# A change to a kernel

A Trainium2 kernel in raw Bass. Each change is traced through the code before it is run; then its result is given, and at the end why.

## The inputs

From the reference program:

~~~python
kernel_name = 'mk_flamingo_gated_d2_seqx_r8_9b3e4b'
~~~

The reference program's inputs, by name, type and shape:

~~~text
x: float32 [16, 128, 256]
ctx_2048: float32 [16, 128, 256]
mask_BxS2_if1: int32 [16, 128]
g_xattn: float32 [2]
g_ffn: float32 [2]
L0_xattn_ln_w: float32 [256]
L0_xattn_ln_b: float32 [256]
L0_xattn_wq: float32 [2048, 256]
L0_xattn_wq_scale: float32 []
L0_xattn_q_in_scale: float32 [256]
L0_xattn_wqx: float32 [2048, 256]
L0_xattn_wqx_scale: float32 []
L0_xattn_qx_in_scale: float32 [256]
L0_xattn_wk: float32 [1024, 256]
L0_xattn_wk_scale: float32 []
L0_xattn_k_in_scale: float32 [256]
L0_xattn_wv: float32 [1024, 256]
L0_xattn_wv_scale: float32 []
L0_xattn_v_in_scale: float32 [256]
L0_xattn_w_kv_x: float32 [2048, 256]
L0_xattn_qln_w: float32 [128]
L0_xattn_qln_b: float32 [128]
L0_xattn_kln_w: float32 [128]
L0_xattn_kln_b: float32 [128]
L0_xattn_qxln_w: float32 [128]
L0_xattn_qxln_b: float32 [128]
L0_xattn_kxln_w: float32 [128]
L0_xattn_kxln_b: float32 [128]
L0_xattn_wproj: float32 [256, 4096]
L0_xattn_proj_w_scale: float32 []
L0_xattn_proj_in_scale: float32 []
L0_xattn_proj_smooth: float32 [4096]
L0_ffn_gate_w: float32 [704, 256]
L0_ffn_up_w: float32 [704, 256]
L0_ffn_down_w: float32 [256, 704]
L0_ffn_gate_s: float32 [704]
L0_ffn_up_s: float32 [704]
L0_ffn_down_s: float32 [256]
L1_xattn_w_q: float32 [256, 256]
L1_xattn_w_k: float32 [64, 256]
L1_xattn_w_v: float32 [64, 256]
L1_xattn_w_o: float32 [256, 256]
L1_xattn_b_o: float32 [256]
L1_ffn_w_gate: float32 [256, 8]
L1_ffn_w1: float32 [8, 256, 1024]
L1_ffn_w2: float32 [8, 1024, 256]
~~~

## The kernel

This version passes the check below. Parts that the changes do not touch are left out, as marked.

~~~python
from contextlib import ExitStack
import numpy as np
import concourse.bass as bass
from concourse import mybir
F32 = mybir.dt.float32
FR = mybir.dt.float32r
BF16 = mybir.dt.bfloat16
I32 = mybir.dt.int32
U32 = mybir.dt.uint32
U16 = mybir.dt.uint16
ALU = mybir.AluOpType
ACT = mybir.ActivationFunctionType
AX = mybir.AxisListType.X
NB = 16
S = 128
# ... lines 16 to 36 left out
    at, n = {}, 0
    for name in SMALL:
        at[name] = n
# ... lines 40 to 44 left out
    def up(self):
        self.n += 1
        return self.sem, 1
    def at(self):
        return self.sem, self.n
def build(nc, x, xctxT, maskT, maskrow, small, wqT, wqxT, wkT, wvT, wkvT, smooth, wprojT, gateT, upT, downT, downs,
# ... lines 51 to 53 left out
    with ctx:
# ... lines 55 to 64 left out
        PA = psum("PA", [128, 1024])
# ... lines 66 to 77 left out
        identb = sb("identb", [128, 128], BF16)
# ... lines 79 to 88 left out
        half = sb("half", [128, 14])
# ... lines 90 to 97 left out
        acs, vs, ps = Steps(s_act), Steps(s_dve), Steps(s_pool)
# ... lines 99 to 105 left out
        def root_input(v, bs):
            r = slice(bs[0], bs[-1] + 1)
            moments(v, xr, bs)
            v.tensor_scalar(rt[:, 0, r], mv[:, r, 1], EPS, None, ALU.add).then_inc(s_lguess, 1)
        def root_power(p, count, bs):
            r = slice(bs[0], bs[-1] + 1)
            p.wait_ge(s_lguess, count)
            p.tensor_tensor(rt[:, 1, r], rt[:, 0, r], half[:, 0:len(bs)], ALU.pow).then_inc(s_lroot, 1)
        def scaled(v, src, dst, bs, signal=None):
            for b in bs:
                i = v.tensor_scalar(dst(b), src(b), mv[:, b, 0:1], rt[:, 1, b:b + 1], ALU.subtract, ALU.mult)
# ... lines 117 to 121 left out
        s_small, s_ident, s_identb, s_th, s_cx = (sem(n) for n in ("small", "ident", "identb", "th", "cx"))
# ... lines 123 to 157 left out
        WV0 = sb("WV0", [128, 2, 256])
        PH = [sb("PH0", [128, 4, H], FR), PH1]
        PLo = [sb("PLo0", [128, 4, H], FR), PLo1]
        RSM = [sb(f"RSM{i}", [128, 2, 2, 128]) for i in range(2)]
        RSV = sb("RSV", [128, 2, 128])
        wm = sb("wm", [128, 2, 7])
# ... lines 164 to 185 left out
        s_rsm = [sem("rsm0"), sem("rsm1")]
        s_w, s_w1, s_wsc, s_wmean, s_wcen, s_wh, s_wl, s_w3, s_ph, s_pl = (
            sem(n) for n in ("w", "w1", "wsc", "wmean", "wcen", "wh", "wl", "w3", "ph", "pl"))
        s_rsv = sem("rsv")
# ... lines 190 to 198 left out
            sem(n) for n in ("S", "mx", "ST", "ex", "LO", "y0", "ys", "rb", "T2", "rt", "C", "add"))
# ... lines 200 to 216 left out
        def raws(g):
            return WR[:], PPP[:] if g == 0 else WR[:]
# ... lines 219 to 232 left out
        def sp_weights(sp, g, c):
            rows_ = slice(128 * c, 128 * c + 128)
# ... lines 235 to 244 left out
            for w, c0, m, o in parts:
                sp.dma_start(raws(g)[c][:, c0:c0 + m], w[rows_, o:o + m]).then_inc(s_w1 if g == 0 and c else s_w, 16)
            if g == 0:
                sp.dma_start(WV0[:, c], wvT[rows_, 0:256]).then_inc(s_w1 if c else s_w, 16)
        def sp_values_smooth(sp, g):
            if g == 0:
                sp.wait_ge(s_sr, 32)
            else:
                sp.wait_ge(s_wcen, 2 * max(g - 2, 0) + 2)
            g_ = g + 1 if g else 0
            sp.dma_start(RSV[:], rsm_d[0:1, 256 * g_:256 * g_ + 512].rearrange("a (g j d) -> a g j d", g=2, j=2)[
                :, :, 0, :].broadcast_to([128, 2, 128])).then_inc(s_rsv, 16)
# ... lines 257 to 266 left out
        def sp_store_values(sp, i):
            g, b = divmod(i, NB)
            bs = slice(S * b, S * b + S)
# ... lines 270 to 295 left out
        def sp_smooth(sp, g):
# ... lines 297 to 300 left out
            for part in range(2):
                r0 = 2048 * part + 256 * g
                sp.dma_start(RSM[g % 2][:, :, 1 - part, :],
                             rsm_d[0:1, r0:r0 + 256].rearrange("a (j d) -> a j d", j=2).broadcast_to([128, 2, 128])).then_inc(
                                 s_rsm[g % 2], 16)
# ... lines 306 to 366 left out
        def pe_first_values(pe, i):
# ... lines 368 to 375 left out
            for c in range(2):
                t = pe.matmul(B2[:, 256:512], xv_[:, c, S * b:S * b + S], WV0[:, c, :], start=c == 0, stop=c == 1)
            t.then_inc(s_v0, 1)
        def pe_proj(pe, i):
            g, b = divmod(i, NB)
            wh, wl = WH[g % 2], WL[g % 2]
            bs = slice(S * b, S * b + S)
# ... lines 383 to 448 left out
        def pe_shifted(pe, i):
# ... lines 450 to 454 left out
            for h in range(4):
                t = pe.matmul(SS[:, 128 * h:128 * h + 128], m[:, h:h + 1].broadcast_to([128, 128]), negib[:],
# ... lines 457 to 469 left out
        def pe_turn(pe, i):
# ... lines 471 to 473 left out
            for h in range(4):
                t = pe.transpose(PT[:, 128 * h:128 * h + 128], RB[i % 2][:, 128 * h:128 * h + 128], identb[:])
            t.then_inc(s_T2, 1)
        def pe_outproj(pe, i):
# ... lines 478 to 481 left out
            for n, w in enumerate((PH[g % 2], PLo[g % 2])):
# ... lines 483 to 539 left out
        def act_weights_scale(a, c):
            raw = raws(0)[c]
            a.wait_ge(*ready_w(0, c))
            for s0, s1, k in ((0, 256, 0), (256, 512, 1), (768, 1024, 2)):
                a.activation(raw[:, s0:s1], raw[:, s0:s1], ACT.Copy, scale=csc[:, k, c:c + 1])
            a.activation(WV0[:, c], WV0[:, c], ACT.Copy, scale=csc[:, 3, c:c + 1]).then_inc(s_wsc, 1)
        def act_weights_upper(a, g, c):
            a.wait_ge(s_wcen, 2 * g + c + 1)
            if g > 1 and c == 0:
                a.wait_ge(s_proj, 16 * (g - 2) + 16)
            n = width(g)
            a.activation(WH[g % 2][:, c, 0:n], raws(g)[c][:, 0:n], ACT.Copy).then_inc(s_wh, 1)
# ... lines 552 to 569 left out
                                 B2[:, 0:384].rearrange("p (n t) -> p n t", t=128)[:, ::2, :], ACT.Identity, bias=col("kb"),
                                 scale=col("kw"))
            t.then_inc(s_evk, 1)
        def act_scale_keys(a, i):
            j, h = divmod(i, 2)
            if h == 0:
                a.wait_ge(s_rstd, j + 1)
            for k in range(4, heads(i // NB)):
                q = QN[i % 4][:, 128 * k:128 * k + 128]
                t = a.activation(q, q, ACT.Copy, scale=yy[j % 2][:, h, k:k + 1])
            t.then_inc(s_mulk, 1)
        def act_expo(a, i):
            a.wait_ge(s_ST, i + 1)
            a.activation(PP[i % 2], SS[:], ACT.Exp, scale=SC0).then_inc(s_ex, 1)
        def act_turned(a, i):
            a.wait_ge(s_T2, i + 1)
            a.activation(RT[:], PT, ACT.Copy).then_inc(s_rt, 1)
        def act_copy_square(a, i):
            q = QN[i % 4]
            a.wait_ge(s_proja, i + 1)
            a.activation(q[:, 0:512], PA[:, 0:512], ACT.Copy)
            if i:
                a.wait_ge(s_red, i)
            a.activation(SQ[:, 0:512], PA[:, 0:512], ACT.Square).then_inc(s_sqa, 1)
            g, b = divmod(i, NB)
            if g == 0:
                a.wait_ge(s_v0, i + 1)
                a.activation(V[i % 7][:, 1, 0:128], B2[:, 256:384], ACT.Copy)
                if i >= 2:
                    a.wait_ge(s_vs[i % 2], stored(0, b - 2))
                a.activation(VST[i % 2][:, 0:128], B2[:, 384:512], ACT.Copy).then_inc(s_vb, 1)
            a.wait_ge(s_proj, i + 1)
            n = 128 * heads(g) - 512
            a.activation(q[:, 512:512 + n], PA[:, 640:640 + n], ACT.Copy)
            a.activation(SQ[:, 512:512 + n], PA[:, 640:640 + n], ACT.Square).then_inc(s_sqb, 1)
            if set_of(g) == "v":
                a.wait_ge(s_vs[i % 2], stored((g + 1) // 2, b - 2))
                a.activation(VST[i % 2][:], PA[:, 768:1024], ACT.Copy)
            a.activation(V[i % 7][:, 0, 0:128], PA[:, 512:640], ACT.Copy).then_inc(s_vev, 1)
        def act_turn_z(a, q4):
            for c, bank in ((0, B1), (1, B2)):
                a.wait_ge(s_tz, 2 * q4 + c + 1)
                a.activation(XF[:, c, 512 * q4:512 * q4 + 512], bank[:], ACT.Copy).then_inc(s_xf, 1)
        def act_attention_0(a):
            a.dma_start(sm[:], small).then_inc(s_small, 16)
            a.dma_start(SR, smooth.rearrange("a (c d) -> (a c) d", d=256)).then_inc(s_sr, 16)
            a.wait_ge(s_small, 16)
            a.activation(th[:], sm[:, AT["gx0"]:AT["gx0"] + 4], ACT.Tanh).then_inc(s_th, 1)
            act_context(a, 0)
            a.wait_ge(s_sc, 1)
            act_weights_scale(a, 0)
            act_weights_scale(a, 1)
            act_quad_turned(a, 0)
            for k in range(8):
                act_quad_scale(a, 0, k)
                if k in (1, 2):
                    act_weights_upper(a, 0, k - 1)
                if k == 3:
                    act_context(a, 1)
            act_quad_turned(a, 1)
            for n in range(N + 9):
                if quad_at(n):
                    q4, k = quad_at(n)
                    act_quad_scale(a, q4, k)
                    act_quad_scale(a, q4, k + 1)
                if 0 <= n - 4 < N:
                    act_evac(a, n - 4)
                if 0 <= n - 5 < N:
                    act_expo(a, n - 5)
                if 0 <= n - 7 < N:
                    act_turned(a, n - 7)
                if 0 <= n - 3 < N:
                    act_scale_keys(a, n - 3)
                if n < N:
                    act_copy_square(a, n)
                if n == 1:
                    act_weights_proj(a, 0)
                for at_, g in weight_steps(n):
                    if at_ == W_SPLIT0 or at_ == W_SPLIT1:
                        act_weights_upper(a, g, at_ == W_SPLIT1)
                    if at_ == W_PROJ:
                        act_weights_proj(a, g)
                if n < 12 and 1 <= n % 4 <= 2:
                    act_context(a, 2 * (n // 4 + 1) + n % 4 - 1)
                if n in (3, 7):
                    act_quad_turned(a, 2 if n == 3 else 3)
                if n in (N + 6, N + 7):
                    act_parts(a, n - N - 6)
                if N + 5 <= n < N + 8:
                    act_turn_z(a, n - N - 5)
                if n == N + 4:
                    act_gate_up_parts(a)
        def dve_quad_round(v, q4, n):
            i = 8 * q4 + n
            y, m, s_ = QY[i % 3], QM[i % 2], QS[i % 2]
            v.wait_ge(s_qm, i + 1)
            if i >= 2:
                v.wait_ge(s_q, i - 1)
            v.scalar_tensor_tensor(out=s_[:], in0=m[:], scalar=QMIN, in1=y[:], op0=ALU.max, op1=ALU.add).then_inc(*vs.up())
            v.wait_ge(*vs.at())
            v.scalar_tensor_tensor(out=s_[:], in0=m[:], scalar=QMIN, in1=s_[:], op0=ALU.max, op1=ALU.subtract).then_inc(s_qs, 1)
        def dve_variances(v, q4):
            v.wait_ge(s_x[q4], 16)
            moments(v, xr, quads[q4])
            r = slice(4 * q4, 4 * q4 + 4)
            v.tensor_scalar(rt[:, 0, r], mv[:, r, 1], 1.0 + EPS, EPS * EPS, ALU.mult, ALU.add).then_inc(s_lguess, 1)
        def dve_normalised(v, q4):
            v.wait_ge(s_lroot, q4 + 1)
            scaled(v, xr, z_of, quads[q4], s_zv)
        def dve_weights_centre(v, g, c):
            i = 2 * g + c
            v.wait_ge(s_wsc, i + 1)
            if i >= 2:
                v.wait_ge(s_wcen, i - 1)
            for h, n in ((0, 4), (5, heads(g) - 4)):
                w_ = raws(g)[c][:, 128 * h:128 * h + 128 * n].rearrange("p (h d) -> p h d", d=128)
                m = wm[:, c, min(h, 4):min(h, 4) + n]
                v.tensor_reduce(m, w_, AX, ALU.add).then_inc(*vs.up())
                v.wait_ge(*vs.at())
                v.tensor_scalar(m, m, 1.0 / 128, None, ALU.mult).then_inc(s_wmean, 1)
        def dve_weights_lower(v, c):
            v.wait_ge(s_wh, c + 1)
            v.tensor_tensor(WL[0][:, c], raws(0)[c], WH[0][:, c], ALU.subtract).then_inc(s_wl, 1)
# ... lines 693 to 695 left out
        def dve_add(v, i):
            b = i % NB
            v.wait_ge(s_C, i + 1)
            v.scalar_tensor_tensor(out=X[:, b, :], in0=PC[:, 0:256], scalar=cx[:, 0:1], in1=X[:, b, :], op0=ALU.mult,
# ... lines 700 to 706 left out
        def dve_mul(v, i):
            j, h = divmod(i, 2)
            y, q = yy[j % 2], QN[i % 4][:].rearrange("p (h d) -> p h d", d=128)
            if h == 0:
                v.wait_ge(s_rstd, j + 1)
            v.tensor_tensor(q[:, 0:4], q[:, 0:4], y[:, h, 0:4].unsqueeze(2).broadcast_to([128, 4, 128]),
                            ALU.mult).then_inc(s_mul, 1)
        def dve_values_scaled(v, i):
            v.wait_ge(s_vev, i + 1)
            if i >= NB:
                v.wait_ge(s_ld[i % 2], 16 * ((i - NB) // 2 + 1))
            if i >= 4:
                v.wait_ge(s_LO, i - 3)
            v.tensor_tensor(VR1[i % 4][:, :, 0:128], V[i % 7][:, :, 0:128], RSM[i // NB % 2][:, 1], ALU.mult).then_inc(s_vq, 1)
        def dve_quant(v, i):
            o = PO[:, :, 0:258].rearrange("p z (j d) -> p z j d", d=129)
            v.wait_ge(s_LO, i + 1)
            v.reciprocal(RL[:].rearrange("p (z j) -> p z j", z=2), o[:, :, :, 128]).then_inc(*vs.up())
            v.wait_ge(*vs.at())
            v.tensor_tensor(Y[:].rearrange("p (z j d) -> p z j d", z=2, j=2), o[:, :, :, 0:128],
                            RL[:].rearrange("p (z j) -> p z j", z=2).unsqueeze(3).broadcast_to([128, 2, 2, 128]),
                            ALU.mult).then_inc(s_y0, 1)
            v.wait_ge(s_y0, i + 1)
            v.tensor_scalar(Y[:], Y[:], QMAX, -QMAX, ALU.min, ALU.max).then_inc(*vs.up())
            v.wait_ge(*vs.at())
            if i:
                v.wait_ge(s_rb, i)
            v.tensor_scalar(M[:].bitcast(U16), Y[:].bitcast(U16), 0x7FFF, None, ALU.bitwise_and).then_inc(*vs.up())
            v.wait_ge(*vs.at())
            v.tensor_scalar(M[:], M[:], QMIN, None, ALU.max).then_inc(*vs.up())
            v.wait_ge(*vs.at())
            v.scalar_tensor_tensor(out=YS[:], in0=Y[:], scalar=1.0 / TWO20, in1=M[:], op0=ALU.mult, op1=ALU.add).then_inc(s_ys, 1)
        def dve_attention_0(v):
            v.wait_ge(s_ident, 1)
            v.tensor_copy(identb[:], identf[:]).then_inc(s_identb, 1)
            v.tensor_scalar(negib[:], identf[:], -1.0, None, ALU.mult).then_inc(s_identb, 1)
            v.wait_ge(s_small, 16)
            v.tensor_tensor(cx[:], col("pws"), col("pis"), ALU.mult).then_inc(*vs.up())
            v.wait_ge(*vs.at())
            v.wait_ge(s_th, 1)
            v.tensor_tensor(cx[:], cx[:], th[:, 0:1], ALU.mult).then_inc(s_cx, 1)
            for k in range(4):
                v.reciprocal(scq[:, k, :], sm[:, AT[kinds[k]]:AT[kinds[k]] + 2]).then_inc(*vs.up())
            v.wait_ge(*vs.at())
            for k in range(4):
                v.tensor_scalar(scn[:, k, :], scq[:, k, :], -1.0, None, ALU.mult).then_inc(*vs.up())
                v.tensor_scalar(csc[:, k, :], sm[:, AT[kinds[k]]:AT[kinds[k]] + 2], col(scales[k]), None, ALU.mult)
            v.wait_ge(*vs.at())
            v.tensor_scalar(scq[:], scq[:], TWO20, None, ALU.mult).then_inc(s_sc, 1)
            v.wait_ge(s_sr, 16)
            v.reciprocal(SRR, SR).then_inc(*vs.up())
            v.wait_ge(*vs.at())
            v.tensor_tensor(SRR[:, 128:256], SRR[:, 128:256], SR[:, 0:128], ALU.mult).then_inc(s_srv, 1)
            dve_variances(v, 0)
            dve_normalised(v, 0)
            dve_weights_centre(v, 0, 0)
            dve_weights_centre(v, 0, 1)
            dve_variances(v, 1)
            for k in range(8):
                dve_quad_round(v, 0, k)
                if k in (1, 2):
                    dve_weights_lower(v, k - 1)
                if k == 5:
                    dve_normalised(v, 1)
            dve_variances(v, 2)
            dve_variances(v, 3)
            for n in range(N + 9):
                if 0 <= n - 5 < N:
                    dve_maximum(v, n - 5)
                if 0 <= n - 8 < N:
                    dve_add(v, n - 8)
                if 0 <= n - 1 < N:
                    dve_reduce(v, n - 1)
                if 0 <= n - 3 < N:
                    dve_mul(v, n - 3)
                if quad_at(n):
                    q4, k = quad_at(n)
                    dve_quad_round(v, q4, k)
                    dve_quad_round(v, q4, k + 1)
                if 0 <= n - 6 < N:
                    dve_quant(v, n - 6)
                if 0 <= n - 2 < N:
                    dve_values_scaled(v, n - 2)
                for at_, g in weight_steps(n):
                    if at_ == W_CENTRE0 or at_ == W_CENTRE1:
                        dve_weights_centre(v, g, at_ == W_CENTRE1)
                if n in (0, 2):
                    dve_normalised(v, 2 + n // 2)
                if n == N + 5:
                    dve_gate_parts(v)
                for q4 in range(3):
                    last = N - NB + 4 * q4 + 3
                    if n == last + 8:
                        v.wait_ge(s_add, last + 1)
                        root_input(v, range(4 * q4, 4 * q4 + 4))
                    if n == last + 9:
                        v.wait_ge(s_lroot, q4 + 5)
                        scaled(v, xr, z_of, range(4 * q4, 4 * q4 + 4), s_lnorm)
        def pool_quad_round(p, q4, n):
            k, c = divmod(n, 2)
            i = 8 * q4 + n
            ts = slice(512 * q4, 512 * q4 + 512)
            dst = XQ[:, k, c, ts] if k < 2 else XK[2 * (q4 % 2) + k - 2][:, c, :]
            if q4 >= 2 and n == 4:
                p.wait_ge(s_proj, 4 * q4 - 4)
                p.wait_ge(s_xs[q4 % 2], 32)
            p.wait_ge(s_qs, i + 1)
            if n == 0:
                p.wait_ge(s_lnt, 2 * q4 + 2)
            p.tensor_scalar(dst, QS[i % 2][:], 448.0, -448.0, ALU.min, ALU.max).then_inc(s_q, 1)
        def pool_context(p, i):
            q4, c = divmod(i, 2)
            ts = slice(512 * q4, 512 * q4 + 512)
            p.wait_ge(s_ch, i + 1)
            p.tensor_tensor(CL[:, c, ts], CR[:], CH[:, c, ts], ALU.subtract).then_inc(s_ctx, 1)
        def pool_weights_scale(p, g, c):
            raw = raws(g)[c]
            p.wait_ge(*ready_w(g, c))
            scaled_ = [(0, 256, 0), (256, 512, 1)]
            if set_of(g):
                scaled_.append((768, 1024, 2 if set_of(g) == "k" else 3))
            for s0, s1, k in scaled_:
                t = p.tensor_scalar(raw[:, s0:s1], raw[:, s0:s1], csc[:, k, c:c + 1], None, ALU.mult)
            t.then_inc(s_wsc, 1)
        def pool_weights_centre(p, g, c):
            i = 2 * g + c
            p.wait_ge(s_wsc, i + 1)
            if c == 0:
                p.wait_ge(s_rsm[g % 2], 32 * (g // 2 + 1))
            raw = raws(g)[c]
            p.tensor_tensor(raw[:, 512:640], raw[:, 512:640], RSM[g % 2][:, 0, 0], ALU.mult)
            if g == 0 or set_of(g) == "v":
                w_ = (raw[:, 768:1024] if g else WV0[:, c]).rearrange("p (g d) -> p g d", g=2)
                p.wait_ge(s_rsv, 16 * ((g + 1) // 2 + 1))
                p.tensor_tensor(w_, w_, RSV[:], ALU.mult)
            for n_, (h, n) in enumerate(((0, 4), (5, heads(g) - 4))):
                w_ = raw[:, 128 * h:128 * h + 128 * n].rearrange("p (h d) -> p h d", d=128)
                m = wm[:, c, min(h, 4):min(h, 4) + n]
                p.wait_ge(s_wmean, 2 * i + n_ + 1)
                t = p.tensor_tensor(w_, w_, m.unsqueeze(2).broadcast_to([128, n, 128]), ALU.subtract)
            t.then_inc(s_wcen, 1)
        def pool_weights_lower(p, g, c):
            p.wait_ge(s_wh, 2 * g + c + 1)
            n = width(g)
            p.tensor_tensor(WL[g % 2][:, c, 0:n], raws(g)[c][:, 0:n], WH[g % 2][:, c, 0:n], ALU.subtract).then_inc(s_wl, 1)
        def pool_weights_proj(p, g):
            p.wait_ge(s_ph, g + 1)
            p.tensor_tensor(PLo[g % 2][:].rearrange("p c n -> p (c n)"), WR[:], PH[g % 2][:].rearrange("p c n -> p (c n)"),
                            ALU.subtract).then_inc(s_pl, 1)
        def pool_rstd(p, i):
            j, h = divmod(i, 2)
            if h:
                n = heads(i // NB)
                v_ = vv[j % 2][:, :, 0:n]
                p.wait_ge(s_red, 2 * j + 2)
                p.tensor_scalar(v_, v_, 1.0 / 128, EPS, ALU.mult, ALU.add).then_inc(*ps.up())
                p.wait_ge(*ps.at())
                p.tensor_tensor(yy[j % 2][:, :, 0:n], v_, half[:, 0:2 * n].rearrange("p (h k) -> p h k", h=2),
                                ALU.pow).then_inc(s_rstd, 1)
        def pool_rounded(p, i):
            p.wait_ge(s_ys, i + 1)
            p.tensor_tensor(RB[i % 2][:], YS[:], M[:], ALU.subtract).then_inc(s_rb, 1)
        def pool_quad_root(p, q4):
            p.wait_ge(s_lguess, q4 + 1)
            p.tensor_tensor(rt[:, 1, 4 * q4:4 * q4 + 4], rt[:, 0, 4 * q4:4 * q4 + 4], half[:, 0:4], ALU.pow).then_inc(s_lroot, 1)
        def pool_attention_0(p):
            p.memset(identf[:], 0.0).then_inc(*ps.up())
            p.wait_ge(*ps.at())
            p.affine_select(out=identf[:], in_=identf[:], compare_op=ALU.not_equal, fill=1.0, base=0, pattern=[[-1, 128]],
                            channel_multiplier=1).then_inc(s_ident, 1)
            p.memset(half[:], -0.5).then_inc(*ps.up())
            p.wait_ge(*ps.at())
            for v_ in V + VR1:
                p.memset(v_[:, :, 128:129], 1.0 / TWO20).then_inc(*ps.up())
            p.wait_ge(*ps.at())
            pool_quad_root(p, 0)
            pool_context(p, 0)
            pool_weights_centre(p, 0, 0)
            pool_weights_centre(p, 0, 1)
            pool_quad_root(p, 1)
            for k in range(8):
                pool_quad_round(p, 0, k)
                if k == 3:
                    pool_context(p, 1)
            pool_quad_root(p, 2)
            pool_quad_root(p, 3)
            for n in range(N + 9):
                if 0 <= n - 1 < N:
                    pool_rstd(p, n - 1)
                if quad_at(n):
                    q4, k = quad_at(n)
                    pool_quad_round(p, q4, k)
                    pool_quad_round(p, q4, k + 1)
                if 0 <= n - 6 < N:
                    pool_rounded(p, n - 6)
                if n == 1:
                    pool_weights_proj(p, 0)
                for at_, g in weight_steps(n):
                    if at_ == W_SCALE0 or at_ == W_SCALE1:
                        pool_weights_scale(p, g, at_ == W_SCALE1)
                    if at_ == W_CENTRE0 or at_ == W_CENTRE1:
                        pool_weights_centre(p, g, at_ == W_CENTRE1)
                    if at_ == W_SPLIT0 or at_ == W_SPLIT1:
                        pool_weights_lower(p, g, at_ == W_SPLIT1)
                    if at_ == W_PROJ:
                        pool_weights_proj(p, g)
                if n < 12 and 1 <= n % 4 <= 2:
                    pool_context(p, 2 * (n // 4 + 1) + n % 4 - 1)
                for q4 in range(3):
                    if n == N - NB + 4 * q4 + 11:
                        root_power(p, q4 + 5, range(4 * q4, 4 * q4 + 4))
        att0.close()
        sb = sbt(ctx)
        LG = sb("LG", [128, NB, E])
        tri = sb("tri", [128, 128], BF16)
        onesb = sb("onesb", [128, 128], BF16)
        order = sb("order", [128, E])
        pcol = sb("pcol", [128, 1])
        bcol = sb("bcol", [128, NB])
        spare = sb("spare", [128, E, 2])
        zrow = nc.dram_tensor("zrow", [NT, 2 * H], F32, kind="Internal").ap()
        kv_stack = ExitStack()
        sb = sbt(kv_stack)
        K6 = sb("K6", [128, G, NT], BF16)
        VS = sb("VS", [128, NB, G, 9])
        ones1 = sb("ones1", [128, 128], BF16)
        MS = sb("MS", [128, NB, 128], BF16)
        mcf = sb("mcf", [128, NB])
        BO = sb("BO", [128, H])
        qsc = nc.dram_tensor("qsc", [3, H, NT], BF16, kind="Internal").ap()
        ksc = nc.dram_tensor("ksc", [3, 64, NT], BF16, kind="Internal").ap()
        QPART = (0, 0, 1, 0, 2, 1)
        KPART = (0, 1, 0, 2, 0, 1)
        NP = len(QPART)
        ffn0 = ExitStack()
        sb = sbt(ffn0)
        WQ = sb("WQ", [128, 2, H])
        T16 = sb("T16", [128, 4096])
# ... lines 945 to 966 left out
        bank = {0: (SS, POa), 1: (POb, PC)}
# ... lines 968 to 983 left out
        def sp_feed_forward_0(sp):
            sp.wait_ge(s_proj, N - NB)
            for n, w in enumerate((gateT, upT)):
# ... lines 987 to 996 left out
            sp.dma_start(DS[:], downs.broadcast_to([128, H])).then_inc(s_fd, 16)
            sp.dma_start(WQ[:], w1q.rearrange("(c p) n -> p c n", p=128)).then_inc(s_wq, 16)
            sp.dma_start(mrow, maskrow.broadcast_to([128, NT])).then_inc(s_row, 16)
            sp.dma_start(mcol[:], maskT).then_inc(s_row, 16)
            sp.dma_start(BO[:], bo.broadcast_to([128, H])).then_inc(s_row, 16)
# ... lines 1002 to 1011 left out
            for half in range(2):
                sp.dma_start(K6[64 * half + 48:64 * half + 49, :, :].rearrange("o g (b t) -> o (g b) t", t=128),
                             ones1[:]).then_inc(s_kg, 16)
                for z in range(NP):
                    r0 = 64 * half + 8 * z
                    sp.dma_start(K6[r0:r0 + 8, :, :], ksc[KPART[z]].rearrange("(g d) t -> d g t", d=8)).then_inc(s_kg, 16)
        def pe_gate_up(pe, q4, n):
# ... lines 1019 to 1025 left out
            for w, ps_, done, ready in zip((0, 1), bank[i % 2], (s_gate, s_up), (s_gl0, s_gl1)):
                if i == 0:
                    pe.wait_ge(ready, 1)
                for c in range(2):
                    for z, (a, b) in enumerate(((GH, XH[q4]), (GL, XH[q4]), (GH, XL[q4]))):
# ... lines 1031 to 1075 left out
        def pe_query_turn(pe, q4):
# ... lines 1077 to 1085 left out
            for c, ps_ in enumerate(turn_banks(q4)):
# ... lines 1087 to 1089 left out
        def pe_query_proj(pe, q4):
# ... lines 1091 to 1093 left out
            for ti, ps_ in enumerate(proj_banks(q4)):
# ... lines 1095 to 1114 left out
        def act_parts(a, q4):
            q = slice(512 * q4, 512 * q4 + 512)
# ... lines 1117 to 1152 left out
        def act_query_turn(a, q4):
            for c, ps_ in enumerate(turn_banks(q4)):
# ... lines 1155 to 1185 left out
        def dve_parts(v, q4):
            q = slice(512 * q4, 512 * q4 + 512)
            v.wait_ge(s_xh, q4 + 1)
            v.tensor_tensor(XL[q4][:], XF[:, :, q], XH[q4][:], ALU.subtract).then_inc(s_xld, 1)
        def dve_gate_parts(v):
            v.wait_ge(s_LO, N)
            v.wait_ge(s_gh, 1)
            v.tensor_tensor(GL[:, 0], GR[:, 0], GH[:, 0], ALU.subtract).then_inc(s_gl0, 1)
        def dve_hidden(v, q4, n):
# ... lines 1195 to 1200 left out
            v.scalar_tensor_tensor(out=HD[q4 % 2][0:m, n, :], in0=bank[i % 2][1][0:m, :],
                                   scalar=sm[0:m, AT["up_s"] + n:AT["up_s"] + n + 1], in1=SG[i % 2][0:m, :], op0=ALU.mult,
                                   op1=ALU.mult).then_inc(s_hd, 1)
        def dve_keys_values(v, q4):
# ... lines 1205 to 1208 left out
            v.tensor_tensor(RK, PAh[0][0:64, :], ks[:, 0, :], ALU.subtract).then_inc(s_kr, 1)
            v.wait_ge(s_ka, 2 * q4 + 2)
            v.tensor_tensor(ks[:, 2, :], RK, ks[:, 1, :], ALU.subtract).then_inc(s_kl, 1)
        def dve_down_weights(v):
            v.wait_ge(s_fd, 48)
            v.tensor_scalar(DS[:], DS[:], th[:, 2:3], None, ALU.mult).then_inc(*vs.up())
            v.wait_ge(*vs.at())
            v.tensor_tensor(DW[:, 0:5, :], DW[:, 0:5, :], DS[:].unsqueeze(1).broadcast_to([128, 5, H]), ALU.mult)
            v.tensor_tensor(DW[0:64, 5, :], DW[0:64, 5, :], DS[0:64, :], ALU.mult).then_inc(s_dw, 1)
        def dve_mask_row(v):
# ... lines 1219 to 1221 left out
            v.tensor_scalar(mrf, mrf, 0.0, NEG, ALU.is_equal, ALU.mult).then_inc(*vs.up())
        def dve_masks(v):
            v.wait_ge(*vs.at())
            v.wait_ge(s_caus, 1)
            v.tensor_tensor(MS[:], mrf.rearrange("p (b m) -> p b m", m=128),
                            caus[:].unsqueeze(1).broadcast_to([128, NB, 128]), ALU.add).then_inc(*vs.up())
            v.tensor_copy(mcf[:], mcol[:]).then_inc(*vs.up())
            v.wait_ge(*vs.at())
            v.tensor_scalar(mcf[:], mcf[:], 0.0, NEG, ALU.is_equal, ALU.mult)
            v.tensor_scalar(BO[:], BO[:], th[:, 1:2], None, ALU.mult).then_inc(s_mask, 1)
# ... lines 1232 to 1244 left out
        def dve_layer_variance(v, q4):
            r = slice(4 * q4, 4 * q4 + 4)
# ... lines 1247 to 1251 left out
        def dve_query_proj(v, q4):
            qs = QS2[q4 % 2]
            for ti in range(2):
                v.wait_ge(s_qpa, 4 * q4 + 2 * ti + 1)
                v.tensor_tensor(RQ[ti], proj_banks(q4)[ti], qs[:, ti, 0, :], ALU.subtract).then_inc(s_qr, 1)
                v.wait_ge(s_qpa, 4 * q4 + 2 * ti + 2)
                v.tensor_tensor(qs[:, ti, 2, :], RQ[ti], qs[:, ti, 1, :], ALU.subtract).then_inc(s_ql, 1)
# ... lines 1259 to 1292 left out
        def pool_parts(p, q4):
            q = slice(512 * q4, 512 * q4 + 512)
            p.wait_ge(s_xh, q4 + 1)
            p.tensor_tensor(XL[q4][:], XF[:, :, q], XH[q4][:], ALU.subtract).then_inc(s_xlp, 1)
        def pool_layer_root(p, layer, q4):
            root_power(p, layer_root_count(layer, q4), range(4 * q4, 4 * q4 + 4))
        def pool_feed_forward_0(p):
            p.wait_ge(s_LO, N)
            p.wait_ge(s_gh, 2)
            p.tensor_tensor(GL[:, 1], GR[:, 1], GH[:, 1], ALU.subtract).then_inc(s_gl1, 1)
# ... lines 1303 to 1307 left out
            p.memset(caus[:], 0.0).then_inc(*ps.up())
            p.wait_ge(*ps.at())
# ... lines 1310 to 1320 left out
            for v1 in V1:
                p.memset(v1[:], 0.0).then_inc(*ps.up())
# ... lines 1323 to 1359 left out
        def raw_bank(i, half):
            return PAh[half] if i < 8 else (B2[:], PAh[0], PAh[1])[(2 * (i - 8) + half) % 3]
        def maxima_read(i, half):
            return N + 2 * i + half + 1
# ... lines 1364 to 1370 left out
        def heads_at(i):
            b, d = divmod(i, 4)
            return b, 2 * d, slice(128 * b, 128 * b + 128)
        def of_block(b):
            return b // 4, slice(128 * (b % 4), 128 * (b % 4) + 128)
        def of_slots(p1):
            return p1[:].rearrange("p (h x n) -> p x h n", h=2, n=128)
        def sp_next_row(sp, b, part):
            bs = slice(128 * b, 128 * b + 128)
# ... lines 1380 to 1386 left out
        def sp_next_rows(sp, k):
            sp.wait_ge(s_lnorm, next_count(next_bs[k][-1]))
            for b in next_bs[k]:
                sp.dma_start(zrow[128 * b:128 * b + 128, 0:H], z_of(b)).then_inc(s_zr, 16)
            bs = slice(next_bs[k][0], next_bs[k][-1] + 1)
            sp.dma_start(zrow.rearrange("(b p) h -> p b h", p=128)[:, bs, H:2 * H], X[:, bs, :]).then_inc(s_zr, 16)
            sp.dma_start(out.rearrange("b p h -> p b h")[:, bs, :], X[:, bs, :]).then_inc(s_out, 16)
        def sp_maxima(sp, b):
            sp.wait_ge(s_mte, b + 1)
            for half in range(2):
                sp.dma_start(Q6[64 * half + 48:64 * half + 49, of_block(b)[0], :, of_block(b)[1]],
                             MT[b % 2][16 * half:16 * half + 16, :]).then_inc(s_mr[b % 2], 16)
        def sp_queries(sp, q4, half):
            if half == 0:
                sp.wait_ge(s_qst[q4], 32)
            for z in range(NP):
                r0 = 64 * half + 8 * z
                src = qsc[QPART[z]].rearrange("(a h d) t -> h d a t", h=2, d=8)[half]
                sp.dma_start(Q6[r0:r0 + 8, q4, :, :], src[:, :, 512 * q4:512 * q4 + 512]).then_inc(
                    s_qg[q4], 16)
        def sp_attention_1(sp):
            sp.wait_ge(s_hd, 12)
            for half in range(2):
                sp_queries(sp, 0, half)
            sp.wait_ge(s_hd, 24)
            for half in range(2):
                sp_queries(sp, 1, half)
            for n in range(LAST):
                b = every(n, 4, 5, NB)
                if b is not None:
                    sp_maxima(sp, b)
                    if b in (2, 3, 8, 9):
                        sp_queries(sp, 2 + b // 8, b % 2)
                if n == 8:
                    sp.wait_ge(s_down, 16)
                    sp.dma_start(WO[:], w1o.rearrange("(c p) n -> p c n", p=128)).then_inc(s_wog, 16)
                    sp.dma_start(WG[:], wgate.rearrange("(c p) n -> p c n", p=128)).then_inc(s_wog, 16)
                for k in range(2):
                    if 0 <= n - 12 * k - 42 < 12:
                        sp_next_row(sp, 4 * k + (n - 12 * k - 42) // 3, (n - 12 * k - 42) % 3)
            sp_load_w(sp, 0)
            for k in range(2, 5):
                sp_next_rows(sp, k)
        def pe_raw(pe, i):
            b, g0, tok_ = heads_at(i)
            if i == 0:
                pe.wait_ge(s_qr, 4)
                pe.wait_ge(s_mask, 1)
                pe.wait_ge(s_kg, 16 * 2 * (NP + 1))
            elif i < 8:
                pe.wait_ge(s_mx, maxima_read(i - 1, 1))
            if i == 8:
                pe.wait_ge(s_fx, 16)
            if i % 16 == 0:
                pe.wait_ge(s_qg[b // 4], 16 * 2 * NP)
            for half in range(2):
                if i >= 8:
                    pe.wait_ge(s_mx, maxima_read(i, half) - 3)
                pe.matmul(raw_bank(i, half), identb[:], MS[:, b, :].unsqueeze(1).broadcast_to([128, 4, 128]), start=True, stop=False)
            for m in range(8):
                half, g2, pp = m % 2, m // 4, m // 2 % 2
                r = slice(64 * half, 64 * half + 8 * NP)
                o = 128 * (2 * g2 + pp)
                t = pe.matmul(raw_bank(i, half)[:, o:o + 128], Q6[r, of_block(b)[0], 2 * (g0 + g2) + pp, of_block(b)[1]],
                              K6[r, g0 + g2, tok_], start=False, stop=m >= 6)
            t.then_inc(s_S, 1)
        def pe_max_turn(pe, b):
            pe.wait_ge(s_mx, maxima_read(4 * b + 3, 1))
            if b:
                pe.wait_ge(s_mte, b)
            else:
                pe.wait_ge(s_silu, 23)
            if b >= 2:
                pe.wait_ge(s_rt, N + 4 * b - 6)
            pe.matmul(maxima_bank(b)[0:32, 256:384], mxb[b % 2][:], negib[:], start=True, stop=True).then_inc(s_mt, 1)
        def pe_shifted_1(pe, i):
            b, g0, tok_ = heads_at(i)
            if i % 4 == 0:
                pe.wait_ge(s_mr[b % 2], MR0 + 32 * (b // 2 + 1))
            if i:
                pe.wait_ge(s_ex, N + i)
            for g2 in range(2):
                g = g0 + g2
                for half in range(2):
                    r = slice(64 * half, 64 * half + 8 * NP + 1)
                    o = 512 * half + 256 * g2
                    t = pe.matmul(STB[:, o:o + 256], K6[r, g, tok_], Q6[r, of_block(b)[0], 2 * g:2 * g + 2, of_block(b)[1]], start=True, stop=True)
            t.then_inc(s_ST, 1)
        def pe_weigh_1(pe, i):
            b, g0, tok_ = heads_at(i)
            if i % 4 == 0:
                pe.wait_ge(s_vp, b + 1)
                pe.wait_ge(s_mte, min(b + 2, NB))
            if i:
                pe.wait_ge(s_rt, N + i)
            pe.wait_ge(s_sel, i + 1)
            for x_ in range(4):
                t = pe.matmul(OT[32 * x_:32 * x_ + 32, 0:256], V1[b % 2][:, g0 + x_ // 2, :],
                              of_slots(P1[i % 4])[:, x_], start=True, stop=True)
            t.then_inc(s_LO, 1)
        def pe_turn_1(pe, u):
            b = u // 2
            pe.wait_ge(s_rt, N + 2 * u + 2)
            if u < 2:
                pe.wait_ge(s_qr, 6)
            if u % 2 == 0 and b:
                pe.wait_ge(s_oe, b)
            if u % 2 and b:
                pe.wait_ge(s_add, N + b)
            for j in range(4):
                e, half = divmod(j, 2)
                o = 256 * half + 128 * e
                t = pe.transpose(TR[u % 2][:, o:o + 128], OTS[u % 2][:, 128 * j:128 * j + 128], identf[:])
            t.then_inc(s_T2, 1)
# ... lines 1501 to 1673 left out
        def dve_maximum_1(v, i):
# ... lines 1675 to 1678 left out
            for half in range(2):
                o = 16 * half + 4 * d
                v.tensor_reduce(mxb[b % 2][:, o:o + 4], raw_bank(i, half).rearrange("p (a m) -> p a m", m=128), AX,
                                ALU.max).then_inc(s_mx, 1)
        def dve_normalise(v, u):
# ... lines 1684 to 1691 left out
            v.tensor_tensor(o, t4[:, :, :, 0:8], rl[:].unsqueeze(3).broadcast_to([128, 2, 8, 8]), ALU.mult).then_inc(s_y0, 1)
        def dve_residual_1(v, b):
            v.wait_ge(s_C, N + b + 1)
            v.wait_ge(s_xb, b + 1)
            v.scalar_tensor_tensor(out=X[:, b, :], in0=PC[:, 0:H], scalar=th[:, 1:2], in1=X[:, b, :], op0=ALU.mult,
# ... lines 1697 to 1703 left out
        def dve_next_root(v, k):
            r = slice(next_bs[k][0], next_bs[k][-1] + 1)
# ... lines 1706 to 1710 left out
        def dve_next_scale(v, k, bs):
            v.wait_ge(s_lroot, layer_root_count(3, k))
            for b in bs:
                t = v.scalar_tensor_tensor(out=z_of(b), in0=X[:, b, :], scalar=mv[:, b, 0:1],
                                           in1=rt[:, 1, b:b + 1].broadcast_to([128, H]), op0=ALU.subtract, op1=ALU.mult)
# ... lines 1716 to 1723 left out
        def dve_last_queries_middle(v, ti):
            v.wait_ge(s_qpa, 13 + 2 * ti)
            v.tensor_tensor(RQ[ti], SS[:], QS2[1][:, ti, 0, :], ALU.subtract).then_inc(s_qr, 1)
        def dve_last_queries_lower(v, ti):
            v.wait_ge(s_qpa, 14 + 2 * ti)
            v.tensor_tensor(QS2[1][:, ti, 2, :], RQ[ti], QS2[1][:, ti, 1, :], ALU.subtract).then_inc(s_ql, 1)
# ... lines 1730 to 1789 left out
        def pool_values(p, b):
            if b == 0:
                p.wait_ge(s_kvr, 4)
                p.wait_ge(*ps.at())
# ... lines 1794 to 1807 left out
        def pool_routing_constants(p):
            p.memset(trif, 1.0).then_inc(*ps.up())
            p.wait_ge(*ps.at())
# ... lines 1811 to 1877 left out
        def bc(ap, n=NB):
            return ap.unsqueeze(2).broadcast_to([128, n, E])
        def be(ap, n):
            return ap.unsqueeze(1).broadcast_to([128, n, E])
        def blocks(k):
            return slice(SETS[k][0], SETS[k][-1] + 1)
# ... lines 1884 to 1947 left out
        def pe_hidden_1(pe, x_, f2):
# ... lines 1949 to 1955 left out
            for z in range(2):
                ff = slice(256 * f2 + 128 * z, 256 * f2 + 128 * z + 128)
                for c in range(2):
                    for k, (a, b) in enumerate(((W1H, DH), (W1L, DH), (W1H, DL))):
# ... lines 1960 to 1962 left out
        def pe_output(pe, x_):
# ... lines 1964 to 1969 left out
            for s2 in range(2):
                ps_ = (B1, PC)[s2]
                for ff in range(8):
                    if s2 == 0 and ff % 2 == 0:
                        pe.wait_ge(s_hd, F24 + 4 * x_ + ff // 2 + 1)
                    for k, (a, b) in enumerate(((HH, W2H), (HL, W2H), (HH, W2L))):
# ... lines 1976 to 1990 left out
        def act_split_w1(a, x_, z):
            i = x_ % 2
            s_ = slice(1024 * z, 1024 * z + 1024)
# ... lines 1994 to 1998 left out
        def act_split_w2(a, x_):
            i = x_ % 2
            for z in range(2):
                s_ = slice(1024 * z, 1024 * z + 1024)
# ... lines 2003 to 2037 left out
        def dve_weights(v):
# ... lines 2039 to 2043 left out
            v.tensor_scalar(WGT, SUM, th[:, 3:4], None, ALU.mult).then_inc(*vs.up())
            for k in range(3):
# ... lines 2046 to 2048 left out
                if k < 2:
                    v.tensor_tensor(REST, (WGT, REST)[k], WT3[:, k, :], ALU.subtract).then_inc(*vs.up())
                t = v.tensor_tensor(RW[:, :, k, :], OHB, bc(WT3[:, k, :]), ALU.mult)
# ... lines 2052 to 2057 left out
        def dve_choose(v, k):
# ... lines 2059 to 2065 left out
            v.tensor_tensor(lg, lg, bc(mx, n), ALU.subtract).then_inc(s_sub, 1)
# ... lines 2067 to 2069 left out
            v.tensor_tensor(oh, oh, be(order[:], n), ALU.mult).then_inc(*vs.up())
# ... lines 2071 to 2075 left out
            v.tensor_tensor(R[:, bs, 0, :], one, bc(bcol[:, bs], n), ALU.mult)
            v.tensor_scalar(R[:, bs, 1, :], one, pcol[:, 0:1], None, ALU.mult).then_inc(s_oh, 1)
        def dve_queue_places(v, k):
            bs, b0, n = blocks(k), SETS[k][0], len(SETS[k])
            v.wait_ge(s_who, k + 1)
            v.tensor_tensor(OH[:, bs, :], locs[:, E * b0:E * (b0 + n)].rearrange("p (b e) -> p b e", e=E), OHB[:, bs, :],
                            ALU.mult).then_inc(*vs.up())
# ... lines 2083 to 2090 left out
        def dve_routing(v):
# ... lines 2092 to 2095 left out
            for z in range(2):
# ... lines 2097 to 2099 left out
                v.scalar_tensor_tensor(out=TI[:, :, z], in0=w[:, 0:E], scalar=128.0, in1=TU[:, :, z], op0=ALU.mult,
# ... lines 2101 to 2104 left out
            for z in range(2):
                v.tensor_tensor(TU[:, :, z], who[z][:, 2 * E:3 * E], spare[:, :, z], ALU.mult).then_inc(*vs.up())
            v.tensor_tensor(TI[:], TI[:], spare[:], ALU.add).then_inc(*vs.up())
            v.wait_ge(*vs.at())
            v.tensor_tensor(TI[:], TI[:], TU[:], ALU.subtract).then_inc(*vs.up())
            v.wait_ge(*vs.at())
            v.tensor_copy(sidx[:], TI[:]).then_inc(s_idx, 1)
        def dve_split_w(v, x_):
# ... lines 2113 to 2115 left out
            for z in range(2):
                h, l, r = (w[i][:].rearrange("p c n -> p (c n)")[:, 1024 * z:1024 * z + 1024] for w in (W1H, W1L, W1))
                v.wait_ge(s_wh, F16 + 4 * x_ + z + 1)
                v.tensor_tensor(l, r, h, ALU.subtract).then_inc(s_wl, 1)
        def dve_tokens(v, x_):
# ... lines 2121 to 2124 left out
            v.tensor_tensor(DL[i][:].rearrange("p c s -> p (c s)"), POa, DH[i][:].rearrange("p c s -> p (c s)"),
                            ALU.subtract).then_inc(s_lg, 1)
        def dve_hidden_lower(v, x_, f2):
# ... lines 2128 to 2132 left out
            v.tensor_tensor(hl, HF[n % 2][:].rearrange("p f s -> p (f s)"), hh, ALU.subtract).then_inc(s_hd, 1)
        def dve_output(v, x_):
# ... lines 2135 to 2137 left out
            for z in range(2):
                v.wait_ge(s_down, F16 + 2 * x_ + z + 1)
                v.scalar_tensor_tensor(out=EO[i][:, z, :], in0=(B1, PC)[z][:, 0:H], scalar=W8[:, x_, z:z + 1],
                                       in1=D[x_ % 3][:, z, H:2 * H], op0=ALU.mult, op1=ALU.add).then_inc(s_fx, 1)
# ... lines 2142 to 2154 left out
        def pool_slots(p):
            p.wait_ge(s_ST, N + N1)
            p.iota(si[:], pattern=[[1, CAP]], base=0, channel_multiplier=0).then_inc(*ps.up())
            p.wait_ge(*ps.at())
# ... lines 2159 to 2170 left out
        def pool_split_w(p, x_):
# ... lines 2172 to 2174 left out
            for z in range(2):
                h, l, r = (w[i][:].rearrange("p c n -> p (c n)")[:, 1024 * z:1024 * z + 1024] for w in (W2H, W2L, W2))
                p.wait_ge(s_wh, F16 + 4 * x_ + z + 3)
                p.tensor_tensor(l, r, h, ALU.subtract).then_inc(s_w3, 1)
# ... lines 2179 to 2234 left out
def lay_out(a):
    def tr(n):
        return np.ascontiguousarray(np.asarray(a[n]).T)
    def cols(v, n):
        v = np.asarray(v)
        if v.size == 1:
            return np.broadcast_to(v.reshape(1, 1), (128, 1))
# ... lines 2242 to 2278 left out
~~~

## The check

Each version is built for the chip and then run in the instruction-level simulator with its race detector on. The run must end, and the outputs must be finite and agree with the reference within bounds. A version can fail by a data race, a semaphore race, a deadlock, NaN or inf, wrong values, a read of memory that it has not written, or a refusal by the build. The simulator fills memory that was never written with NaN and refuses most reads of bytes that still belong to an earlier tile. The race detector takes semaphore waits and drains, with what follows from them, as order. Queue order serves between TensorE's matmuls and transposes, except in the row-tile case below; on another engine it does not order a compute instruction's write after an earlier compute instruction's read, whatever the distance. It also counts as data races, when nothing orders them, two engines on one PSUM bank and 32-partition quadrant, reads included; two matmuls from different row tiles of one tiling mode into one bank and quadrant; and two Pool instructions in which different Q7 cores both read or both write the same 16 partitions, the cores being counted from each operand's start partition. A wait on an engine's compute instruction covers its earlier compute instructions. Most reads of SBUF or PSUM bytes last written under another tensor's name are refused, padding included.

## Change 1, to the kernel above

~~~diff
--- before.py
+++ after.py
@@ -1439,10 +1439,12 @@
                 pe.wait_ge(s_fx, 16)
             if i % 16 == 0:
                 pe.wait_ge(s_qg[b // 4], 16 * 2 * NP)
-            for half in range(2):
-                if i >= 8:
+            for n, (rows_, half) in enumerate(((0, 0), (1, 1), (1, 0), (0, 1))):
+                if i >= 8 and n < 2:
                     pe.wait_ge(s_mx, maxima_read(i, half) - 3)
-                pe.matmul(raw_bank(i, half), identb[:], MS[:, b, :].unsqueeze(1).broadcast_to([128, 4, 128]), start=True, stop=False)
+                r = slice(64 * rows_, 64 * rows_ + 64)
+                pe.matmul(raw_bank(i, half), identb[r, :], MS[r, b, :].unsqueeze(1).broadcast_to([64, 4, 128]), start=n < 2,
+                          stop=False)
             for m in range(8):
                 half, g2, pp = m % 2, m // 4, m // 2 % 2
                 r = slice(64 * half, 64 * half + 8 * NP)
~~~

### Trace

1. The diff is one hunk in `pe_raw`. The two-trip `half` loop becomes four trips over `(rows_, half)` = (0,0), (1,1), (1,0), (0,1). The `s_mx` wait is limited to `n < 2`. Each mask matmul takes partitions `r` = 0:64 or 64:128 of `identb` and `MS`, broadcast to [64, 4, 128]. `start` becomes `n < 2`. It touches `raw_bank(i, half)` (`PAh[0]`, `PAh[1]`, `B2`), `identb`, `MS` and `s_mx`.

2. Waits. No wait is removed: n=0 has half 0 and n=1 has half 1, so `pe.wait_ge(s_mx, maxima_read(i, half) - 3)` runs once per half as before. At i=8 the values are N+14 and N+15; at i=9 they are N+16 and N+17. Trips n=2 and n=3 write banks already waited for on the same queue. The values equal those of the passing code, so no semaphore race or deadlock arises here.

3. Banks by hand. For i=0..7, half 0 goes to `PAh[0]` and half 1 to `PAh[1]`. At i=8, index (0+half)%3 gives `B2` and `PAh[0]`. At i=9, indices 2 and 0 give `PAh[1]` and `B2`. At i=10, indices 1 and 2 give `PAh[0]` and `PAh[1]`. With `heads_at` giving four trips per block and NB=16, the last trip is i=63: (110+half)%3 gives 2 and 0, that is `PAh[1]` and `B2`. The two halves always sit in different banks. The definition of `PAh` is left out.

4. Operand legality. The stationary `identb[r, :]` is [64,128] and the moving `MS[r, b, :]` is [64,4,128]. Both are bf16 in SBUF and start on the same partition, 0 or 64. The output is 128 partitions from partition 0 with 512 fp32 columns, one bank. The Trainium skill, "TensorE: Matmul & The Clock Gate", states that the tile row follows the operands' start partition and may be 0, 32, 64 or 96. So `rows_` 0 is the row tile at 0 and `rows_` 1 is the row tile at 64, both legal.

5. Writers before reads. `identb` is written whole by `v.tensor_copy(identb[:], identf[:])`. `MS` is written whole in `dve_masks`, ahead of the instruction that increments `s_mask`, and `pe.wait_ge(s_mask, 1)` stands at i=0. The new reads are subsets of those bytes under the same names, so nothing unwritten is read.

6. Values, if executed in issue order. `identb[0:64,:].T @ MS[0:64]` gives mask rows 0-63 on output partitions 0-63 and zeros on 64-127; the upper slice gives the complement. The bank of half 0 gets n=0 (lower rows, `start=True`), then n=2 (upper rows, accumulate). The bank of half 1 gets n=1 (upper, `start=True`), then n=3 (lower, accumulate). Each starting matmul writes all four quadrants and 512 columns, so all written-bits are set and the second adds. The sum is the full mask. The eight score matmuls with `start=False` then accumulate as before, and the arithmetic holds.

7. Do two row tiles now write one bank with nothing between them? At i=0, n=0 writes `PAh[0]` from the tile at row 0 and n=2 writes `PAh[0]` from the tile at row 64. Both have 64 rows and 128 columns, so they share a tiling mode, and both cover all four quadrants. Between them stands only n=1, a matmul into the other bank. None of the four matmuls carries `then_inc`. At i=0 the condition `i >= 8` is false, so no wait is issued at all. For i≥8 the `s_mx` wait before n=1 refers to a VectorE reduce of an earlier trip, which cannot cover n=0 of this trip. The Trainium skill, "PSUM — Partial Sum Buffer", states that different row tiles cannot access one bank at once and that software must synchronise them; measured, such writes raise a collision error or give silently wrong sums. The check excludes queue order across row tiles. The pair n=0, n=2 is therefore an unordered conflict on every schedule.

8. Remaining neighbours. n=1 (row 64) and n=3 (row 0) collide likewise in `PAh[1]`. The score loop keeps `r = slice(64 * half, 64 * half + 8 * NP)`, 48 rows with NP=6, so half 0 writes its bank from row 0 and half 1 from row 64. Each bank formerly saw one full-array matmul and then one row tile. Now m=0 (row 0) follows n=2 (row 64) into the bank of half 0, and m=1 (row 64) follows n=3 (row 0) into the bank of half 1, again without a wait. How 48 rows are classed as a tiling mode the Trainium skill does not say; step 7 does not depend on it. No allocation changes.

9. Weighing. Operands, waits, initialisation and arithmetic close in steps 2 to 6. The conflict of step 7 is certain and is met at the first `pe_raw` call, i=0, when n=2 writes `PAh[0]` after n=0 from another row tile. The forecast is a data race reported as a PSUM bank conflict between two row tiles.

Verdict before the run: it fails with a data race (chance of passing: 5 in 100).

### Result

The version failed with a data race.

~~~text
PsumBankConflict: PSUM bank conflict (core 0): PE WRITE(PA) and the earlier PE WRITE(PA) both use PSUM bank 0, partitions 0-31, and nothing orders them: the earlier instruction is PE instruction #6839 and engine PE is only synchronized with PE instructions through #6832. PSUM collision: two Tensor Engine matmuls from different row tiles (stationary operands at SBUF partitions 0 and 64, tiling mode 64x128) write the same PSUM bank quadrant (partitions 0-127 and 0-127) without ordering. The PE array runs different row tiles of one tiling mode concurrently; on trn2 this is NRT error 1004 (PSUM_COLLISION) at 4 or more fp32 columns per matmul and silently wrong sums at 1-2 columns.
Prior Instruction I-8548 :  PE Matmult wait:S[s_qg0]>=192 out=[dt.float32@PA_set:[[1024, 128], [1, 512]]] in=[dt.bfloat16@MS_set:[[2048, 64], [0, 4], [1, 128]], dt.bfloat16@identb_set:[[128, 64], [1, 128]]] start_tensor_calc=True stop_tensor_calc=False tile_size=(64, 128) tile_position=(0, 0) 
Current Instruction I-8550 :  PE Matmult out=[dt.float32@PA_set:[[1024, 128], [1, 512]]] in=[dt.bfloat16@MS_set+131072:[[2048, 64], [0, 4], [1, 128]], dt.bfloat16@identb_set+8192:[[128, 64], [1, 128]]] start_tensor_calc=False stop_tensor_calc=False tile_size=(64, 128) tile_position=(64, 0) 
~~~

## Trying a fix

Step 7 found this: I-8548 (tile position 0) and I-8550 (64) share PA's bank 0 unordered; step 8 names `PAh[1]` and the scores. A repair needs one semaphore wait between the pairs; swapping the pairs then leaves each bank in the row tile of its scores.

~~~diff
--- before.py
+++ after.py
@@ -1440,10 +1440,13 @@
             if i % 16 == 0:
                 pe.wait_ge(s_qg[b // 4], 16 * 2 * NP)
-            for n, (rows_, half) in enumerate(((0, 0), (1, 1), (1, 0), (0, 1))):
+            for n, (rows_, half) in enumerate(((1, 0), (0, 1), (0, 0), (1, 1))):
                 if i >= 8 and n < 2:
                     pe.wait_ge(s_mx, maxima_read(i, half) - 3)
                 r = slice(64 * rows_, 64 * rows_ + 64)
-                pe.matmul(raw_bank(i, half), identb[r, :], MS[r, b, :].unsqueeze(1).broadcast_to([64, 4, 128]), start=n < 2,
-                          stop=False)
+                t = pe.matmul(raw_bank(i, half), identb[r, :], MS[r, b, :].unsqueeze(1).broadcast_to([64, 4, 128]), start=n < 2,
+                              stop=False)
+                if n == 1:
+                    t.then_inc(s_mask, 1)
+                    pe.wait_ge(s_mask, i + 2)
             for m in range(8):
                 half, g2, pp = m % 2, m // 4, m // 2 % 2
~~~

The wait after n=1 covers both opening matmuls, and the scores then follow their own row tile in queue order. `s_mask` holds 1 from `dve_masks`, so trip i reaches `i + 2`; `PE` adds only after its wait for 1, hence other waits for 1 stay safe. The risks are a left-out increment of `s_mask`, the tile class of the 48-row scores and earlier writers of `B2`; all look small. Chance of passing: 86 in 100.

The patched version passed the check.

The run confirms that one wait on `s_mask` after n=1, with the pairs swapped, closes the fault; neither was tested alone, and the patched version was not run on a chip. The patch cures the fault. It gives up the overlap of the two pairs: n=2 also waits for n=1, in the other bank. That no left-out line increments `s_mask` or is upset by its higher count was a guess that the pass bears out.

## Why change 1 failed

The rule is in the message and in the Trainium skill, "PSUM — Partial Sum Buffer": different row tiles may not access one bank at once, and software must order them. Before the change the mask matmul used the full array, another tiling mode, outside the check's rule. The score matmuls were protected within one call because `half` selects both the rows and the bank, and across calls, where the banks rotate from i=8 on, by the `s_mx` waits.

A run on a chip could fail too: the page reports error 1004 at four or more fp32 columns, and these have 512 (not run on a chip).

The trace in hindsight. Step 7 decided it, naming the reported pair and the 64-row mode. Step 7 says "no wait is issued at all" at i=0; read for the whole call this is false: four waits (`s_qr`, `s_mask`, `s_kg`, `s_qg`) precede n=0, though none falls between n=0 and n=2. Step 3 rested on the left-out `PAh`; the message places half 0 in `PA`, bank 0. The further pairs of step 8 were not reached in the failing run. In the patched version the wait orders n=1 before the other writer of its bank, and the swap puts each bank's scores after their own row tile. Step 6's arithmetic was for the old order; the patched version, which opens each bank with the opposite rows, passed with the same sum.

To carry over. When a full-array matmul is split into row slices that accumulate into one PSUM output, list the row tile and bank of every neighbouring matmul; two row tiles of one tiling mode writing one bank and quadrant need a semaphore wait or a drain between them, since queue order does not serve. Order the slices so that the last one shares its row tile with the matmuls that follow into that bank, or put a wait or a drain there too.
